# Rescheduling the hand-over from the recurrence to the expert phase: final residual adds, weight-load waits and pacing, drain of the last two units, PSUM bank rotation of the down projection

A Trainium2 kernel in raw Bass, reviewed for correctness before it was run.

## The reference

~~~python
import numpy as np
import jax
import jax.numpy as jnp
def _softmax(x, axis=-1):
    return jax.nn.softmax(x, axis=axis)
def _gelu(x):
    return jax.nn.gelu(x, approximate=True)
def _silu(x):
    return jax.nn.silu(x)
def _sigmoid(x):
    return jax.nn.sigmoid(x)
def _layernorm(x, axis=-1, eps=1e-05):
    m = jnp.mean(x, axis=axis, keepdims=True)
    v = jnp.var(x, axis=axis, keepdims=True)
    return (x - m) / jnp.sqrt(v + eps)
def _scatter_add(tgt, idx, src, axis=0):
    return tgt.at[idx].add(src)
def _segment_sum(src, seg, n):
    return jax.ops.segment_sum(src, seg, n)
kernel_name = 'mk_xattn_ffn_d1_seqx_r2_ccf6ff'
def setup_inputs(seed: int=0):
    np.random.seed(seed)
    _w = jnp.asarray
    def _rec_inputs():
        import jax
        import jax.numpy as jnp
        _rk = jax.random.key(seed)
        x = 0.0001212 + 1 * jax.random.normal(jax.random.fold_in(_rk, 1), (4, 1024, 1024), jnp.float32)
        _lenS = 1024 - jax.random.randint(jax.random.fold_in(_rk, 7), (4,), 0, max(1, 1024 // 4) + 1, jnp.int32)
        _lenS2 = 1024 - jax.random.randint(jax.random.fold_in(_rk, 8), (4,), 0, max(1, 1024 // 4) + 1, jnp.int32)
        _ctx_2048P = jax.random.normal(jax.random.fold_in(_rk, 11), (4, 16, 1024), jnp.float32)
        _ctx_2048c = jax.random.dirichlet(jax.random.fold_in(_rk, 511), 0.3 * jnp.ones((16,), jnp.float32), (4, 1024))
        _ctx_2048t = jnp.einsum('bsk,bkd->bsd', _ctx_2048c, _ctx_2048P)
        _ctx_2048t = _ctx_2048t * jax.lax.rsqrt(jnp.mean(jnp.square(_ctx_2048t)) + 1e-12) * 0.953939
        ctx_2048 = 0.000173663 + 1.0001 * (_ctx_2048t + 0.3 * jax.random.normal(jax.random.fold_in(_rk, 611), (4, 1024, 1024), jnp.float32))
        return (x, ctx_2048)
    x, ctx_2048 = _rec_inputs()
    def _L0_xattn_setup():
        import jax, jax.numpy as jnp
        import numpy as np
        B_DIM, T_DIM, C_DIM = (16, 512, 1024)
        def _wkv(w, u, k, v):
            Bn, Tn, Cn = k.shape
            NEG_INF = jnp.float32(-1e+38)
            def step(carry, kv_t):
                p, q, o = carry
                kt, vt = kv_t
                no = jnp.maximum(o, u + kt)
                A = jnp.exp(o - no)
                E = jnp.exp(u + kt - no)
                y = (A * p + E * vt) / (A * q + E)
                no2 = jnp.maximum(w + o, kt)
                A2 = jnp.exp(w + o - no2)
                E2 = jnp.exp(kt - no2)
                return ((A2 * p + E2 * vt, A2 * q + E2, no2), y)
            init = (jnp.zeros((Bn, Cn), k.dtype), jnp.zeros((Bn, Cn), k.dtype), jnp.full((Bn, Cn), NEG_INF, k.dtype))
            kT = jnp.moveaxis(k, 1, 0)
            vT = jnp.moveaxis(v, 1, 0)
            _, yT = jax.lax.scan(step, init, (kT, vT))
            return jnp.moveaxis(yT, 0, 1)
        key = jax.random.key(seed)
        k1, k2, k3, k4 = jax.random.split(key, 4)
        w = -jnp.exp(jax.random.normal(k1, (C_DIM,), jnp.float32))
        u = jax.random.normal(k2, (C_DIM,), jnp.float32)
        k = jax.random.normal(k3, (B_DIM, T_DIM, C_DIM), jnp.float32)
        v = jax.random.normal(k4, (B_DIM, T_DIM, C_DIM), jnp.float32)
        return {'B': B_DIM, 'T': T_DIM, 'C': C_DIM, 'w': w, 'u': u, 'k': k, 'v': v}
    _L0_xattn_all = _L0_xattn_setup()
    _L0_xattn_in = {k: v for k, v in _L0_xattn_all.items() if k in ('w', 'u')}
    del _L0_xattn_all
    def _L0_ffn_setup():
        import jax, jax.numpy as jnp
        import numpy as np
        B, S, D, E, FF, TOPK = (4, 1024, 1024, 8, 256, 2)
        key = jax.random.key(seed)
        k0, k1, k2, k3, k4 = jax.random.split(key, 5)
        x = jax.random.normal(k0, (B, S, D), dtype=jnp.float32)
        router_w = jax.random.normal(k1, (E, D), dtype=jnp.float32) * 0.02
        w1 = jax.random.normal(k2, (E, D, FF), dtype=jnp.float32) * 0.02
        w2 = jax.random.normal(k3, (E, FF, D), dtype=jnp.float32) * 0.02
        w3 = jax.random.normal(k4, (E, D, FF), dtype=jnp.float32) * 0.02
        return {'x': x, 'router_w': router_w, 'w1': w1, 'w2': w2, 'w3': w3}
    _L0_ffn_all = _L0_ffn_setup()
    _L0_ffn_in = {k: v for k, v in _L0_ffn_all.items() if k in ('router_w', 'w1', 'w2', 'w3')}
    del _L0_ffn_all
    return {'x': x, 'ctx_2048': ctx_2048, 'L0_xattn_w': _L0_xattn_in['w'], 'L0_xattn_u': _L0_xattn_in['u'], 'L0_ffn_router_w': _L0_ffn_in['router_w'], 'L0_ffn_w1': _L0_ffn_in['w1'], 'L0_ffn_w2': _L0_ffn_in['w2'], 'L0_ffn_w3': _L0_ffn_in['w3']}
def reference(x, ctx_2048, L0_xattn_w, L0_xattn_u, L0_ffn_router_w, L0_ffn_w1, L0_ffn_w2, L0_ffn_w3):
    import jax
    import jax.numpy as jnp
    def _L0_xattn_ref(B, T, C, w, u, k, v):
        import jax, jax.numpy as jnp
        import numpy as np
        B_DIM, T_DIM, C_DIM = (16, 512, 1024)
        def _wkv(w, u, k, v):
            Bn, Tn, Cn = k.shape
            NEG_INF = jnp.float32(-1e+38)
            def step(carry, kv_t):
                p, q, o = carry
                kt, vt = kv_t
                no = jnp.maximum(o, u + kt)
                A = jnp.exp(o - no)
                E = jnp.exp(u + kt - no)
                y = (A * p + E * vt) / (A * q + E)
                no2 = jnp.maximum(w + o, kt)
                A2 = jnp.exp(w + o - no2)
                E2 = jnp.exp(kt - no2)
                return ((A2 * p + E2 * vt, A2 * q + E2, no2), y)
            init = (jnp.zeros((Bn, Cn), k.dtype), jnp.zeros((Bn, Cn), k.dtype), jnp.full((Bn, Cn), NEG_INF, k.dtype))
            kT = jnp.moveaxis(k, 1, 0)
            vT = jnp.moveaxis(v, 1, 0)
            _, yT = jax.lax.scan(step, init, (kT, vT))
            return jnp.moveaxis(yT, 0, 1)
        return _wkv(w, u, k, v)
    def _L0_ffn_ref(x, router_w, w1, w2, w3):
        import jax, jax.numpy as jnp
        import numpy as np
        B, S, D, E, FF, TOPK = (4, 1024, 1024, 8, 256, 2)
        bsz, seq, dim = x.shape
        num_experts = router_w.shape[0]
        x_flat = x.reshape(-1, dim)
        expert_scores = x_flat @ router_w.T
        top_scores, selected = jax.lax.top_k(expert_scores, TOPK)
        top_scores = jax.nn.softmax(top_scores.astype(jnp.float32), axis=-1).astype(x.dtype)
        flat_expert_idx = selected.reshape(-1)
        num_tokens_per_expert = jnp.bincount(flat_expert_idx, length=num_experts)
        sorted_indices = jnp.argsort(flat_expert_idx, stable=True)
        scatter_indices = sorted_indices // TOPK
        x_gathered = x_flat[scatter_indices]
        scores_sorted = top_scores.reshape(-1)[sorted_indices]
        xb = x_gathered.astype(jnp.bfloat16)
        gs = num_tokens_per_expert.astype(jnp.int32)
        w1b = w1.astype(jnp.bfloat16)
        w2b = w2.astype(jnp.bfloat16)
        w3b = w3.astype(jnp.bfloat16)
        x1 = jax.lax.ragged_dot(xb, w1b, gs)
        x3 = jax.lax.ragged_dot(xb, w3b, gs)
        h = jax.nn.silu(x1) * x3
        routed = jax.lax.ragged_dot(h, w2b, gs).astype(x.dtype)
        weighted = routed * scores_sorted[:, None]
        out_flat = jnp.zeros_like(x_flat).at[scatter_indices].add(weighted)
        return out_flat.reshape(bsz, seq, dim)
    x = x + _L0_xattn_ref(4, 1024, 1024, L0_xattn_w, L0_xattn_u, _layernorm(x, axis=-1), ctx_2048)
    x = x + _L0_ffn_ref(_layernorm(x, axis=-1), L0_ffn_router_w, L0_ffn_w1, L0_ffn_w2, L0_ffn_w3)
    return x
_drawn_inputs = setup_inputs
def setup_inputs(seed=0):
    import zlib
    import numpy as np
    out = dict(_drawn_inputs(seed))
    spreads = {}
    factors = {}
    for name, (base, spread) in spreads.items():
        noise = np.random.default_rng([zlib.crc32(name.encode()), seed]).standard_normal(out[name].shape)
        drawn = base * np.exp(spread * noise) if base else spread * noise
        out[name] = jnp.asarray(drawn.astype(out[name].dtype))
    for name, factor in factors.items():
        out[name] = (out[name] * factor).astype(out[name].dtype)
    return out
~~~

## The kernel before

This version passed the check below.

Parts that the change does not touch are left out, as marked.

~~~python
from contextlib import ExitStack
import concourse.bass as bass
from concourse import mybir
ALU = mybir.AluOpType
ACT = mybir.ActivationFunctionType
AX_X = mybir.AxisListType.X
F32 = mybir.dt.float32
BF16 = mybir.dt.bfloat16
I32 = mybir.dt.int32
U32 = mybir.dt.uint32
P = 128
EPS = 1e-5
U_CAP = 50.0
DMA = 16
class Signal:
    def __init__(self, handle):
        self.handle, self.count = handle, 0
class Streams:
    def __init__(self, engines):
        self.lists = {e: [] for e in engines}
        self.passed = {}
    def put(self, engine, instruction, signal=None, by=1):
        self.lists[engine].append((instruction, signal, by))
        if signal is None:
            return None
        signal.count += by
        return signal, signal.count
    def wait(self, engine, *marks):
        for mark in marks:
# ... lines 30 to 43 left out
def wkv_moe(nc, x, ctx, decay, bonus, router, w1, w2, w3, out):
    B, T, D = x.shape
    E, _, FF = w1.shape
    TOPK = 2
    TOKENS = B * T
    UNIT = 512
    UT = UNIT // P
    UNITS = TOKENS // UNIT
    PER_ROW = T // UNIT
    J = D // P
    GROUPS = 2
    GT = TOKENS // GROUPS
    GTILES = GT // P
    GUNITS = UNITS // GROUPS
    KT = GT * TOPK // P + E - 1
    REGION = GT // P + 1
    GREG = E * REGION
    FC = FF // P
# ... lines 62 to 65 left out
    sorted_x = nc.dram_tensor("sorted_x", [GROUPS * GREG * P, D], BF16, kind="Internal").ap()
    expert_y = [nc.dram_tensor(f"expert_y{g}", [KT * P, D], BF16, kind="Internal").ap() for g in range(GROUPS)]
    residual = nc.dram_tensor("residual", [TOKENS, D], F32, kind="Internal").ap()
    with ExitStack() as stack:
        def sb(name, shape, dt):
            return stack.enter_context(nc.sbuf_tensor(name, shape, dt))
        def sig(name):
            return Signal(stack.enter_context(nc.semaphore(name)))
        w13_sb = sb("w13_sb", [P, E * J * 2 * FF], BF16)
        w2_sb = sb("w2_sb", [P, E * FC * D], BF16)
        XUNITS, NSLOTS = 3, 6
        XSLOTS = XUNITS * UT
# ... lines 78 to 80 left out
        ND = 3
# ... lines 82 to 87 left out
        LATE = UT * D * 2 // (J * 2 * FF)
        x_third = w13_sb[:, (E - LATE) * J * 2 * FF:].bitcast(F32).rearrange("p (i d) -> p i d", i=UT)
        assert UNITS % XUNITS == XUNITS - 1
        def x_unit(u):
            k = u % XUNITS
            return x_third if k == XUNITS - 1 else x_sb[:, k * UT:(k + 1) * UT, :]
        def x_tile(t):
            return x_unit(t // UT)[:, t % UT, :]
        ident = sb("ident", [P, P], F32)
        zero_b = sb("zero_b", [P, D], BF16)
# ... lines 98 to 136 left out
        TAB = GTILES * (1 + TOPK) + 4 * E + KT * (4 + 2 * E)
        tab = sb("tab", [P, TAB], F32)
        XS, YB, PICKS = 8, 4, NSLOTS // TOPK
# ... lines 140 to 150 left out
        CB = len(res_slots)
        bank = [stack.enter_context(nc.psum_tensor(f"bank{i}", [P, 512], F32)) for i in range(8)]
        ps_e, ps_b, ps_x, ps_v, ps_score, ps_small = bank[0], bank[1], bank[2:4], bank[4:6], bank[6], bank[7]
        s_const, s_setup_dma, s_setup_pe, s_setup_dve, s_setup_act = map(
            sig, ("s_const", "s_setup_dma", "s_setup_pe", "s_setup_dve", "s_setup_act"))
        s_x = [sig(f"s_x_in{i}") for i in range(XSLOTS)]
        s_v = [sig(f"s_v_in{i}") for i in range(2 * UT)]
        s_spill = [sig(f"s_spill{i}") for i in range(2)]
        s_stats, s_norm1, s_nmr1, s_exp, s_ev, s_ev_dve = map(
            sig, ("s_stats", "s_norm1", "s_nmr1", "s_exp", "s_ev", "s_ev_dve"))
        s_te, s_tv, s_tx, s_router, s_back = map(sig, ("s_te", "s_tv", "s_tx", "s_router", "s_back"))
        s_scan, s_den, s_num, s_log, s_inv, s_y, s_x1t, s_x1 = map(
            sig, ("s_scan", "s_den", "s_num", "s_log", "s_inv", "s_y", "s_x1t", "s_x1"))
        s_sum_xy, s_x1t_act = sig("s_sum_xy"), sig("s_x1t_act")
        s_route, s_norm2, s_nmr2, s_soft, s_weight, s_xn, s_rank = map(
            sig, ("s_route", "s_norm2", "s_nmr2", "s_soft", "s_weight", "s_xn", "s_rank"))
        s_scatter = [sig(f"s_scatter{i}") for i in range(NSLOTS)]
        s_pad, s_w13 = sig("s_pad"), sig("s_w13")
        s_w2 = sig("s_w2")
        s_table, s_total = sig("s_table"), sig("s_total")
        s_xs = [sig(f"s_xs{i}") for i in range(XS)]
        s_h, s_silu, s_gate, s_ht, s_htc, s_yp, s_ya, s_yd = map(
            sig, ("s_h", "s_silu", "s_gate", "s_ht", "s_htc", "s_yp", "s_ya", "s_yd"))
        s_yout = [sig(f"s_yout{i}") for i in range(YB)]
# ... lines 175 to 178 left out
        S = Streams(("sync", "gpsimd", "scalar", "vector", "tensor"))
        put, wait = S.put, S.wait
        def diagonal(tile, compare, fill):
            made = put("gpsimd", lambda g: g.memset(tile[:, :], 1.0 - fill), s_const)
            wait("gpsimd", made)
            return put("gpsimd", lambda g: g.affine_select(
                out=tile[:, :], in_=tile[:, :], compare_op=compare, fill=fill, base=0,
                pattern=[[-1, P]], channel_multiplier=1), s_const)
# ... lines 187 to 249 left out
        def load_w13(e, part):
            w = (w1, w3)[part]
            return put("gpsimd", lambda g: g.dma_start(
                w13[:, e, :, part * FF:(part + 1) * FF], w[e].rearrange("(c p) f -> p c f", p=P)), s_w13, DMA)
        def load_w2(e):
            return put("gpsimd", lambda g, e=e: g.dma_start(
                w2v[:, e, :, :], w2[e].rearrange("(c p) d -> p c d", p=P)), s_w2, DMA)
        x_in, v_in, stat, nrm, nmr, e_in, ev_in = {}, {}, {}, {}, {}, {}, {}
        te, tv, tx, den, num, inv, ym, x1t, x1m, routed_pe = {}, {}, {}, {}, {}, {}, {}, {}, {}, {}
        carried, scanned, added, spilled, squared, xn_m, scattered, copied_scores, route = (
            {}, {}, {}, {}, {}, {}, {}, {}, {})
        TENSOR_ADDS = (0, 1, 2, 3, 4, 5)
        N = UNITS * J
# ... lines 263 to 290 left out
        def half(h):
            return slice(h * D // 2, (h + 1) * D // 2)
        def exponential(t, h):
            u, i, k = t // UT, t % UT, t % XSLOTS
# ... lines 295 to 304 left out
        def turn(n):
            u, j = divmod(n, J)
            buf = ek_all[u % 2]
            for part, (dst, marks, free, done, s) in enumerate((
                    (ps_e, e_in, den.get(n - 1), te, s_te), (ps_v[n % 2], ev_in, num.get(n - 2), tv, s_tv))):
                wait("tensor", const, free)
                if j % (J // 2) == 0:
                    wait("tensor", *(marks[u * UT + i, j // (J // 2)] for i in range(UT)))
                for i in range(UT):
                    done[n] = put("tensor", lambda t, i=i, dst=dst, part=part: t.transpose(
                        dst[:, i * P:(i + 1) * P], buf[:, part, i, j * P:(j + 1) * P], ident[:, :]),
                        s if i == UT - 1 else None)
        def turn_x(n):
            u, j = divmod(n, J)
            wait("tensor", x1t.get(n - 2))
            for i in range(UT):
                tx[n] = put("tensor", lambda t, i=i: t.matmul(
                    ps_x[n % 2][:, i * P:(i + 1) * P], x_unit(u)[:, i, j * P:(j + 1) * P], ident[:, :],
                    is_transpose=True, start=(i == 0), stop=(i == UT - 1 and not on_tensor(n)),
                    skip_group_check=True), s_tx if i == UT - 1 else None)
        def scan_exp(n):
            if (n // J) % PER_ROW:
                carried[n] = put("vector", lambda v: v.tensor_copy(
                    scan_sb[:, n % 2, :, 0:1], state[:, n % J, :].unsqueeze(2)), s_scan)
            scan(n, 0, ps_e, te[n])
        def scan(n, part, src, turned_m):
            j, first = n % J, (n // J) % PER_ROW == 0
            sums = scan_sb[:, n % 2, part, :]
            wait("vector", turned_m, carried.get(n))
            if first:
                put("vector", lambda v: v.tensor_copy(sums[:, 0:1], src[:, 0:1]), s_scan)
            scanned[n, part] = put("vector", lambda v: v.tensor_tensor_scan(
                out=sums[:, 1:UNIT + 1], data0=decay_k[:, j:j + 1].to_broadcast([P, UNIT]), data1=src[:, :],
                initial=0.0 if first else sums[:, 0:1], op0=ALU.mult, op1=ALU.add), s_scan)
        def add_bonus(n, part, src, dst, signal):
            j = n % J
            wait("vector", scanned[n, part])
            return put("vector", lambda v: v.scalar_tensor_tensor(
                out=dst[:, n % ND, :], in0=src[:, :], scalar=bonus_k[:, j:j + 1],
                in1=scan_sb[:, n % 2, part, 0:UNIT], op0=ALU.mult, op1=ALU.add), signal)
        def make_den(n):
            scan(n, 1, ps_v[n % 2], tv[n])
            wait("vector", ym.get(n - ND))
            den[n] = add_bonus(n, 0, ps_e, den_sb, s_den)
        def make_num(n):
            wait("vector", added.get(n - ND))
            num[n] = add_bonus(n, 1, ps_v[n % 2], num_sb, s_num)
            if (n // J) % PER_ROW < PER_ROW - 1:
                put("vector", lambda v: v.tensor_copy(
                    state[:, n % J, :].unsqueeze(2), scan_sb[:, n % 2, :, UNIT:UNIT + 1]), s_scan)
        def divide(n):
            j = n % J
            wait("scalar", den[n])
            mark = put("scalar", lambda a: a.activation(den_sb[:, n % ND, :], den_sb[:, n % ND, :], ACT.Ln,
                                                        scale=scale_k[:, j:j + 1]), s_log)
            wait("scalar", mark)
            inv[n] = put("scalar", lambda a: a.activation(den_sb[:, n % ND, :], den_sb[:, n % ND, :], ACT.Exp,
                                                          bias=shift_k[:, j:j + 1], scale=-1.0), s_inv)
        def quotient(n):
            wait("gpsimd", inv[n], num[n])
            ym[n] = put("gpsimd", lambda g: g.tensor_tensor(num_sb[:, n % ND, :], num_sb[:, n % ND, :],
                                                            den_sb[:, n % ND, :], ALU.mult), s_y)
        def on_tensor(n):
            return (n + 2) % J in TENSOR_ADDS
        def add_residual(n):
            wait("vector", tx[n], ym[n], routed_pe.get(n - 2), router_summed, summed)
            x1t[n] = added[n] = put("vector", lambda v: v.tensor_tensor(
                x1t_sb[:, n % 2, :], ps_x[n % 2][:, :], num_sb[:, n % ND, :], ALU.add), s_x1t)
        def accumulate(n):
            wait("tensor", ym[n])
            added[n] = put("tensor", lambda t: t.matmul(
                ps_x[n % 2][:, :], ident[:, :], num_sb[:, n % ND, :], start=False, stop=True,
                skip_group_check=True), s_sum_xy)
        def keep_sum(n):
            wait("scalar", added[n], routed_pe.get(n - 2), summed)
            x1t[n] = put("scalar", lambda a: a.activation(x1t_sb[:, n % 2, :], ps_x[n % 2][:, :], ACT.Copy),
                         s_x1t_act)
        def turn_back(n):
            u, j = divmod(n, J)
            wait("tensor", x1t[n], x1m.get(n - 1))
            if j == 0:
                wait("tensor", copied_scores.get(u - 1))
            for i in range(UT):
                put("tensor", lambda t, i=i: t.matmul(
                    ps_score[:, i * R1:(i + 1) * R1], x1t_sb[:, n % 2, i * P:(i + 1) * P],
                    router_t[:, j, :], start=(j == 0 and i == 0), stop=(j == J - 1), skip_group_check=True))
            for i in range(UT):
                routed_pe[n] = put("tensor", lambda t, i=i: t.transpose(
                    ps_b[:, i * P:(i + 1) * P], x1t_sb[:, n % 2, i * P:(i + 1) * P], ident[:, :]),
                    s_back if i == UT - 1 else None)
        def keep_x1(n):
            u, j = divmod(n, J)
            wait("scalar", routed_pe[n])
            x1m[n] = put("scalar", lambda a: a.activation(
                x_unit(u)[:, :, j * P:(j + 1) * P],
                ps_b[:, :].rearrange("p (i c) -> p i c", i=UT), ACT.Copy), s_x1)
        def spill(u):
            wait("sync", x1m[u * J + J - 1])
            spilled[u] = put("sync", lambda s: s.dma_start(
                residual[u * UNIT:(u + 1) * UNIT, :].rearrange("(i p) d -> p i d", p=P), x_unit(u)),
                s_spill[u % 2], DMA)
        def second_mean(u):
            wait("vector", routed_pe[u * J + J - 1], xn_m.get((u - 1) * UT + UT - 1))
            copied_scores[u] = put("vector", lambda v: v.tensor_copy(
                sc_sb[:, :, :], ps_score[:, 0:UT * R1].rearrange("p (i e) -> p i e", i=UT)), s_route)
            wait("vector", copied_scores[u])
            route["mean", u] = put("vector", lambda v: v.tensor_scalar(negmean[:, :], sc_sb[:, :, E], -1.0 / D,
                                                                       None, ALU.mult), s_route)
        def square(t):
            u, i = divmod(t, UT)
            wait("scalar", x1m[u * J + J - 1], route["mean", u], scattered.get(t - NSLOTS))
            squared[t] = put("scalar", lambda a: a.activation(
                xn_sb[:, t % NSLOTS, :], x_tile(t), ACT.Square, bias=negmean[:, i:i + 1],
                accum_out=sumsq[:, i:i + 1]), s_norm2)
        def second_std(u):
            wait("scalar", squared[u * UT + UT - 1], route.get(("soft", u - 1)))
            if u == UNITS - 1:
                put("scalar", lambda a: a.preload_act_table_set("natural_log_exp_and_others"))
            mark = put("scalar", lambda a: a.activation(norm2[:, 0, :], sumsq[:, :], ACT.Ln, scale=1.0 / D,
                                                        bias=eps_sb[:, 0:1]), s_norm2)
            wait("scalar", mark)
# ... lines 426 to 546 left out
        def group_scattered(g):
            last = (g + 1) * GTILES
            return [scattered[t] for t in range(last - NSLOTS, last)]
        def table_steps(g):
            M = REGION - 1
            o = [0]
            def space(shape):
# ... lines 554 to 557 left out
                o[0] += size
                return a.rearrange("p (a b) -> p a b", b=shape[-1]) if len(shape) > 1 else a
            C = GTILES * TOPK
            steps, tiles, upto, one, kk, past, row, exp_, used, move, shift, products = (
                space((M,)), space((E,)), space((E,)), space((E,)), space((KT,)), space((KT, E)), space((KT,)),
                space((KT,)), space((KT,)), space((E,)), space((C,)), space((KT * E,)))
            over, same, prod = (products[:, 0:n * m].rearrange("p (a b) -> p a b", b=m)
                                for n, m in ((E, M), (C, E), (KT, E)))
            assert o[0] <= TAB
            made = []
            def constants():
                wait("gpsimd", route.get(("table", g - 1)), route["counted", g])
                put("gpsimd", lambda q: q.iota(steps, pattern=[[P, M]], base=0, channel_multiplier=0,
                                               allow_small_or_imprecise_dtypes=True), s_const)
                put("gpsimd", lambda q: q.memset(one, 1.0), s_const)
                made.append(put("gpsimd", lambda q: q.iota(kk, pattern=[[1, KT]], base=0, channel_multiplier=0,
                                                           allow_small_or_imprecise_dtypes=True), s_const))
            rows_i = place_i[:, g * GTILES:(g + 1) * GTILES, :].rearrange("p t k -> p (t k)")
            group_experts = expert_sb[:, g * GTILES:(g + 1) * GTILES, :].rearrange("p t k -> p (t k)")
            arithmetic = [
                lambda v: v.tensor_tensor(over, cnt_sb[:, g, :].unsqueeze(2).to_broadcast([P, E, M]),
                                          steps.unsqueeze(1).to_broadcast([P, E, M]), ALU.is_gt),
                lambda v: v.tensor_reduce(tiles, over, AX_X, ALU.add),
                lambda v: v.tensor_tensor_scan(out=upto, data0=one, data1=tiles, initial=0.0,
                                               op0=ALU.mult, op1=ALU.add),
                lambda v: v.tensor_tensor(past, kk.unsqueeze(2).to_broadcast([P, KT, E]),
                                          upto.unsqueeze(1).to_broadcast([P, KT, E]), ALU.is_ge),
                lambda v: v.tensor_reduce(exp_, past, AX_X, ALU.add),
                lambda v: v.tensor_tensor(move, upto, tiles, ALU.subtract),
                lambda v: v.scalar_tensor_tensor(out=move, in0=move, scalar=float(P), in1=region_row[:, g, :],
                                                 op0=ALU.mult, op1=ALU.subtract),
                lambda v: v.tensor_tensor(same, group_experts.unsqueeze(2).to_broadcast([P, C, E]),
                                          iota_e[:, :].unsqueeze(1).to_broadcast([P, C, E]), ALU.is_equal),
                lambda v: v.tensor_tensor(same, same, move.unsqueeze(1).to_broadcast([P, C, E]), ALU.mult),
                lambda v: v.tensor_reduce(shift, same, AX_X, ALU.add),
                lambda v: v.tensor_scalar(tiles, tiles, -1.0, float(REGION), ALU.mult, ALU.add),
                lambda v: v.tensor_tensor(prod, past, tiles.unsqueeze(1).to_broadcast([P, KT, E]), ALU.mult),
                lambda v: v.tensor_reduce(row, prod, AX_X, ALU.add),
                lambda v: v.tensor_tensor(row, row, kk, ALU.add),
                lambda v: v.tensor_scalar(used, exp_, float(E), None, ALU.is_lt),
                lambda v: v.tensor_tensor(row, row, used, ALU.mult),
                lambda v: v.tensor_scalar(table_i[:, g, 0, :], row, float(P), float(g * GREG * P),
                                          ALU.mult, ALU.add),
                lambda v: v.tensor_scalar(table_i[:, g, 1, :], exp_, float(E - 1), None, ALU.min)]
            def step(fn):
                wait("vector", made[0])
                route["table", g] = put("vector", fn, s_table)
                wait("vector", route["table", g])
            def shift_rows():
                wait("vector", *group_scattered(g))
                route["shifted", g] = put("vector", lambda v: v.tensor_tensor(rows_i, rows_i, shift, ALU.add),
                                          s_table)
            return [constants] + [lambda fn=fn: step(fn) for fn in arithmetic] + [shift_rows]
        xs_in, hm, sm, gm, htm, htcm, ypm, yam, ydm, yout = {}, {}, {}, {}, {}, {}, {}, {}, {}, {}
        W13_E, W2_E = J * 2 * FF, FC * D
        KTS = KT * GROUPS
        AHEAD = XS - 2
        UP_BANKS, TURN_BANKS = (ps_e, ps_v[0]), (ps_v[1], ps_x[0])
        DOWN_BANKS = (ps_b, ps_x[1]), (ps_score, ps_small)
        ROUTED = 3
        def all_of(signal):
            return signal, signal.count
        def down_banks(k):
            return DOWN_BANKS[k % 2 if k >= ROUTED else 0]
        def row_of(engine, k):
            g, kk = divmod(k, KT)
            return engine.value_load(table_i[0:1, g, 0, kk:kk + 1], min_val=0,
                                     max_val=(GROUPS * GREG - 1) * P)
        def load_sorted(k):
            g = k // KT
            wait("sync", route["table", g], route["pad", g], *group_scattered(g), tv[N - 1], hm.get(k - XS))
            xs_in[k] = put("sync", lambda s: s.dma_start_transpose(
                out=xs_sb[:, k % XS, :, :], in_=sorted_x[bass.ds(row_of(s, k), P), :]), s_xs[k % XS], DMA)
        expert_of = {}
        def gate_up(k):
            g, kk = divmod(k, KT)
            wait("tensor", route["table", g], *map(all_of, (s_w13, s_w2)), xs_in[k], num[N - 1], gm.get(k - 2))
            for c in range(J):
                def go(t, c=c):
                    if c == 0:
                        expert_of[k] = t.value_load(table_i[0:1, g, 1, kk:kk + 1], min_val=0, max_val=E - 1)
                    return t.matmul(UP_BANKS[k % 2][:, :], xs_sb[:, k % XS, c, :],
                                    w13_sb[:, bass.ds(expert_of[k] * W13_E + c * 2 * FF, 2 * FF)],
                                    start=(c == 0), stop=(c == J - 1))
                hm[k] = put("tensor", go, s_h if c == J - 1 else None)
        def gate(k):
            wait("scalar", hm[k], gm.get(k - 2), added[N - 3], added[N - 2])
            sm[k] = put("scalar", lambda a: a.activation(silu_sb[:, k % 2, :], UP_BANKS[k % 2][:, 0:FF], ACT.Silu), s_silu)
            wait("vector", sm[k], htm.get(k - 2))
            gm[k] = put("vector", lambda v: v.tensor_tensor(h_sb[:, k % 2, :], silu_sb[:, k % 2, :],
                                                            UP_BANKS[k % 2][:, FF:2 * FF], ALU.mult), s_gate)
        def turn_h(k):
            wait("tensor", gm[k], htcm.get(k - 2), x1t[N - 2])
            dst = TURN_BANKS[k % 2][:, :].bitcast(BF16)
            for c in range(FC):
                htm[k] = put("tensor", lambda t, c=c: t.transpose(dst[:, c * P:(c + 1) * P],
                                                                  h_sb[:, k % 2, c * P:(c + 1) * P], ident_b[:, :]),
                             s_ht if c == FC - 1 else None)
            wait("vector", htm[k], ypm.get(k - 2))
            htcm[k] = put("vector", lambda v: v.tensor_copy(ht_sb[:, k % 2, :], dst[:, 0:FF]), s_htc)
        def down(k):
            banks, former = down_banks(k), k - 1 if k < ROUTED else k - 2
            wait("tensor", htcm[k], x1m[N - 1], x1t[N - 1], yam.get(former), ydm.get(former))
            if k == ROUTED:
                wait("tensor", route["counted", GROUPS - 1], copied_scores[UNITS - 1])
            for half in range(2):
                for c in range(FC):
                    ypm[k] = put("tensor", lambda t, half=half, c=c: t.matmul(
                        banks[half][:, :], ht_sb[:, k % 2, c * P:(c + 1) * P],
                        w2_sb[:, bass.ds(expert_of[k] * W2_E + c * D + half * 512, 512)],
                        start=(c == 0), stop=(c == FC - 1)), s_yp if c == FC - 1 else None)
            wait("scalar", ypm[k], yout.get(k - YB))
            yam[k] = put("scalar", lambda a: a.activation(y_sb[:, k % YB, 0:512], banks[0][:, :],
                                                          ACT.Copy), s_ya)
            wait("vector", ypm[k], yout.get(k - YB))
            ydm[k] = put("vector", lambda v: v.tensor_copy(y_sb[:, k % YB, 512:D], banks[1][:, :]), s_yd)
        def store_rows(k):
            wait("sync", yam[k], ydm[k])
            yout[k] = put("sync", lambda s: s.dma_start(
                expert_y[k // KT][k % KT * P:(k % KT + 1) * P, :], y_sb[:, k % YB, :]),
                          s_yout[k % YB], DMA)
        res_in, picks, sums_m, outs = {}, {}, {}, {}
        KEPT = (UNITS - 2) * UT
        def res_slot(t):
            return res_slots[t % CB] if t < KEPT else x_tile(t)
        def load_residual(t):
            if t < KEPT:
                wait("sync", num[N - 1], ym[N - 1], routed_pe[N - 1], *spilled.values(), outs.get(t - CB))
                res_in[t] = put("sync", lambda s: s.dma_start(res_slot(t), residual[t * P:(t + 1) * P, :]),
                                s_res[t % CB], DMA)
        def pick(t):
            g = t // GTILES
            wait("gpsimd", *(yout[k] for k in range((g + 1) * KT - YB, (g + 1) * KT)), sums_m.get(t - PICKS),
                 route["shifted", g])
            if t < PICKS:
                wait("gpsimd", *group_scattered(GROUPS - 1))
            for k in range(TOPK):
                picks[t] = put("gpsimd", lambda q, k=k: q.indirect_dma_start(
                    out=pick_sb[:, t % PICKS, k, :], out_offset=None, in_=expert_y[g],
                    in_offset=bass.IndirectOffsetOnAxis(ap=place_i[:, t, k:k + 1], axis=0)), s_pick[t % PICKS], DMA)
        def add_rows(t):
            wait("vector", picks[t], res_in.get(t), route["soft", t // UT])
            if t == KEPT:
                wait("vector", *(xn_m[t] for t in range(KEPT, TOKENS // P)))
            for k in range(TOPK):
                sums_m[t] = put("vector", lambda v, k=k: v.scalar_tensor_tensor(
                    out=res_slot(t), in0=pick_sb[:, t % PICKS, k, :], scalar=weight_sb[:, t, k:k + 1],
                    in1=res_slot(t), op0=ALU.mult, op1=ALU.add), s_sum)
                wait("vector", sums_m[t])
            wait("scalar", sums_m[t])
            slot = t % CB if t < KEPT else CB + t % 2
            outs[t] = put("scalar", lambda a: a.dma_start(out_rows[t * P:(t + 1) * P, :], res_slot(t)),
                          s_out[slot], DMA)
        def expert_step(m):
            if m < KTS:
                gate_up(m)
                gate(m)
            if 0 <= m - 1 < KTS:
                turn_h(m - 1)
            if 0 <= m - 2 < KTS:
# ... lines 718 to 722 left out
        NORMED = (7, 7, 8, 9)
        SCATTERS = {j: 1 for j in range(8, 16)}
        PADS = {j: 1 for j in range(12, 12 + E)}
        def finish(u, j):
            t0 = u * UT
            if j == 4:
                if u < UNITS - 2:
                    spill(u)
                best_two(u)
# ... lines 732 to 735 left out
            if j == 6:
# ... lines 737 to 739 left out
                score_gap(u)
            if j == (6 if u == UNITS - 1 else 7):
                weights(u)
            for i, at in enumerate(NORMED):
                if j == at:
                    normed_row(t0 + i)
            if j == 8 and u % GUNITS == GUNITS - 1:
                count_group(u // GUNITS)
            if j == 9 and u % GUNITS == GUNITS - 1:
                pad_rows(u // GUNITS)
            if j == 7:
                places(u)
            for _ in range(SCATTERS.get(j, 0)):
                i, k = divmod(dispatched.setdefault(("scatters", u), 0), TOPK)
                scatter(t0 + i, k)
                dispatched["scatters", u] += 1
            if u % GUNITS == GUNITS - 1:
                for _ in range(PADS.get(j, 0)):
                    pad_expert(u // GUNITS, dispatched.setdefault(("pads", u), 0))
                    dispatched["pads", u] += 1
        EXPONENTIALS = (1, 2, 3, 4), (5, 6, 7, 8)
        def prepare(u, j):
            t0 = u * UT
            if j < UT:
                first_norm(t0 + j)
                first_std(t0 + j)
            for h in range(2):
                for i in range(UT):
                    if j == EXPONENTIALS[h][i]:
                        exponential(t0 + i, h)
                    if j == EXPONENTIALS[h][i] + 1:
                        weigh_ctx(t0 + i, h)
        for t in range(UT):
            load_x(t)
        for t in range(UT):
            load_ctx(t)
        for t in range(UT, 2 * UT):
            load_x(t)
        for t in range(UT, 2 * UT):
            load_ctx(t)
        for t in range(2 * UT, 3 * UT):
            load_x(t)
        for t in range(UT):
            first_norm(t)
            first_std(t)
            exponential(t, 0)
        for h in range(2):
            for t in range(UT):
                if h:
                    exponential(t, h)
                if t % 2 == 0 or h:
                    weigh_ctx(t, h)
                else:
                    weigh_ctx(t, h, "vector", s_ev_dve)
        late = [(e, part) for e in range(E - LATE) for part in range(2)]
        table = []
        last_weights = [lambda e=e: load_w2(e) for e in range(3)]
        last_weights += [lambda e=e, part=part: load_w13(e, part) for e in range(E - LATE, E) for part in range(2)]
        last_weights += [lambda e=e: load_w2(e) for e in range(3, E)]
        LATE_LOADS = (1, 2, 1, 2, 1, 2, 1, 2)
        FLUSH = 4
        for n in range(N + FLUSH):
            u, j = divmod(n, J)
            if n < N:
                turn(n)
                scan_exp(n)
            if u >= 1 and j == 3:
                second_mean(u - 1)
            if 0 <= n - 1 < N:
                quotient(n - 1)
            if 0 <= n - 2 < N:
                accumulate(n - 2) if on_tensor(n - 2) else add_residual(n - 2)
            if 0 <= n - 1 < N:
                turn_x(n - 1)
            if 0 <= n - 4 < N:
                keep_x1(n - 4)
            if 0 <= n - 3 < N:
                turn_back(n - 3)
            if n < N:
                make_den(n)
            for age in range(1, 4):
                if u >= age:
                    finish(u - age, j + (age - 1) * J)
            if u + 1 < UNITS:
                prepare(u + 1, j)
            if 1 <= u < UNITS:
                prepare(u, j + J)
            if 0 <= n - 2 < N and on_tensor(n - 2):
                keep_sum(n - 2)
            if n < N:
                make_num(n)
                divide(n)
            for i, at in enumerate(NORMED):
                v = u + 2 - at // J
                if j == at % J and 3 <= v < UNITS:
                    load_x(v * UT + i)
            if j == 1 and 2 <= u + 1 < UNITS:
                for i in range(UT):
                    load_ctx((u + 1) * UT + i)
            if late and n >= 2:
                load_w13(*late.pop(0))
            if u == UNITS - 1:
                wait("gpsimd", tv[u * J - 1])
                if j >= 2:
                    wait("gpsimd", xn_m[(UNITS - 2) * UT - 1], spilled[UNITS - 3])
                for _ in range(LATE_LOADS[j]):
                    last_weights.pop(0)()
            if n == (GUNITS + 1) * J + 2:
                table = table_steps(0)
            if table:
                table.pop(0)()
            if n == N:
                for k in range(AHEAD):
                    load_sorted(k)
            if n in (N, N + 1, N + FLUSH - 1):
                expert_step(min(n - N, 2))
        for m in range(FLUSH - 1, KTS + 3):
            for j in (2 * m - FLUSH + 2, 2 * m - FLUSH + 3):
                finish(UNITS - 2, j + J)
                finish(UNITS - 1, j)
            if m == KT // 2:
                table = table_steps(GROUPS - 1)
            if table:
                table.pop(0)()
                table.pop(0)() if table else None
            expert_step(m)
            if m == KT - 2:
                for t in range(CB):
                    load_residual(t)
            c, odd = divmod(m - KT - 3, 2)
            if c >= 0 and not odd and c < GTILES:
                pick(c)
            if c >= 1 and not odd and c - 1 < GTILES:
                add_rows(c - 1)
                load_residual(c - 1 + CB)
        for t in range(GTILES, TOKENS // P):
            pick(t)
            if t > GTILES:
                add_rows(t - 1)
                load_residual(t - 1 + CB)
        add_rows(TOKENS // P - 1)
        for s in (*s_out, *s_yout, *s_spill, *s_scatter, s_pad):
            wait("sync", (s, s.count))
        block = stack.enter_context(nc.Block())
        block.sync(lambda e: S.emit("sync", e))
        block.gpsimd(lambda e: S.emit("gpsimd", e))
        block.scalar(lambda e: S.emit("scalar", e))
        block.vector(lambda e: S.emit("vector", e))
        block.tensor(lambda e: S.emit("tensor", e))
_INS = ['x', 'ctx_2048', 'L0_xattn_w', 'L0_xattn_u', 'L0_ffn_router_w', 'L0_ffn_w1', 'L0_ffn_w2', 'L0_ffn_w3']
def kernel(**inputs):
    import numpy as _np
    import concourse.bacc as _bacc
    from concourse import mybir as _mybir
    from concourse.bass_utils import run_bass_kernel_spmd as _run
    nc = _bacc.Bacc("TRN2", target_bir_lowering=False, num_devices=1)
    arrays, args = {}, []
    for name in _INS:
        a = _np.ascontiguousarray(inputs[name])
        arrays[f"in_{name}_dram"] = a
        args.append(nc.dram_tensor(f"in_{name}_dram", a.shape, _mybir.dt.from_np(a.dtype), kind="ExternalInput").ap())
    out = nc.dram_tensor("out_0_dram", inputs['x'].shape, _mybir.dt.float32, kind="ExternalOutput").ap()
    wkv_moe(nc, *args, out)
    r = _run(nc, [arrays], core_ids=[0])
    return r.results[0]["out_0_dram"]
~~~

## The change

The change smooths the transition between the WKV recurrence and the expert matmuls. The last two residual adds move from the tensor engine to the vector engine, and the up projection waits only for its own weights while the down projection waits for w2. The remaining routing work of the last two units is spread over one step per expert tile instead of two. The down projection therefore stays on its single bank pair for longer before it starts to alternate with the score and rank banks.

~~~diff
--- before.py
+++ after.py
@@ -364,9 +364,9 @@
             wait("gpsimd", inv[n], num[n])
             ym[n] = put("gpsimd", lambda g: g.tensor_tensor(num_sb[:, n % ND, :], num_sb[:, n % ND, :],
                                                             den_sb[:, n % ND, :], ALU.mult), s_y)
         def on_tensor(n):
-            return (n + 2) % J in TENSOR_ADDS
+            return (n + 2) % J in TENSOR_ADDS and n < N - 2
         def add_residual(n):
             wait("vector", tx[n], ym[n], routed_pe.get(n - 2), router_summed, summed)
             x1t[n] = added[n] = put("vector", lambda v: v.tensor_tensor(
                 x1t_sb[:, n % 2, :], ps_x[n % 2][:, :], num_sb[:, n % ND, :], ALU.add), s_x1t)
@@ -613,9 +613,9 @@
         KTS = KT * GROUPS
         AHEAD = XS - 2
         UP_BANKS, TURN_BANKS = (ps_e, ps_v[0]), (ps_v[1], ps_x[0])
         DOWN_BANKS = (ps_b, ps_x[1]), (ps_score, ps_small)
-        ROUTED = 3
+        ROUTED = 8
         def all_of(signal):
             return signal, signal.count
         def down_banks(k):
             return DOWN_BANKS[k % 2 if k >= ROUTED else 0]
@@ -630,9 +630,9 @@
                 out=xs_sb[:, k % XS, :, :], in_=sorted_x[bass.ds(row_of(s, k), P), :]), s_xs[k % XS], DMA)
         expert_of = {}
         def gate_up(k):
             g, kk = divmod(k, KT)
-            wait("tensor", route["table", g], *map(all_of, (s_w13, s_w2)), xs_in[k], num[N - 1], gm.get(k - 2))
+            wait("tensor", route["table", g], all_of(s_w13), xs_in[k], num[N - 1], gm.get(k - 2))
             for c in range(J):
                 def go(t, c=c):
                     if c == 0:
                         expert_of[k] = t.value_load(table_i[0:1, g, 1, kk:kk + 1], min_val=0, max_val=E - 1)
@@ -656,9 +656,9 @@
             wait("vector", htm[k], ypm.get(k - 2))
             htcm[k] = put("vector", lambda v: v.tensor_copy(ht_sb[:, k % 2, :], dst[:, 0:FF]), s_htc)
         def down(k):
             banks, former = down_banks(k), k - 1 if k < ROUTED else k - 2
-            wait("tensor", htcm[k], x1m[N - 1], x1t[N - 1], yam.get(former), ydm.get(former))
+            wait("tensor", htcm[k], all_of(s_w2), x1m[N - 1], x1t[N - 1], yam.get(former), ydm.get(former))
             if k == ROUTED:
                 wait("tensor", route["counted", GROUPS - 1], copied_scores[UNITS - 1])
             for half in range(2):
                 for c in range(FC):
@@ -795,9 +795,9 @@
         table = []
         last_weights = [lambda e=e: load_w2(e) for e in range(3)]
         last_weights += [lambda e=e, part=part: load_w13(e, part) for e in range(E - LATE, E) for part in range(2)]
         last_weights += [lambda e=e: load_w2(e) for e in range(3, E)]
-        LATE_LOADS = (1, 2, 1, 2, 1, 2, 1, 2)
+        LATE_LOADS = (1, 1, 2, 2, 2, 2, 1, 1)
         FLUSH = 4
         for n in range(N + FLUSH):
             u, j = divmod(n, J)
             if n < N:
@@ -853,11 +853,10 @@
                     load_sorted(k)
             if n in (N, N + 1, N + FLUSH - 1):
                 expert_step(min(n - N, 2))
         for m in range(FLUSH - 1, KTS + 3):
-            for j in (2 * m - FLUSH + 2, 2 * m - FLUSH + 3):
-                finish(UNITS - 2, j + J)
-                finish(UNITS - 1, j)
+            finish(UNITS - 2, m + 1 + J)
+            finish(UNITS - 1, m + 1)
             if m == KT // 2:
                 table = table_steps(GROUPS - 1)
             if table:
                 table.pop(0)()
~~~

## The check

The check is the build for the chip, then a run in the instruction-level simulator with its race detector on. The run must end, and the outputs must be finite and agree with the reference within bounds. The ways it can end:

A. it passes
B. a data race: two accesses to the same memory (SBUF, PSUM or DRAM) that nothing orders, a PSUM bank conflict among them
C. a semaphore race: a wait that different increments can meet, or an increment or clear that is not ordered with a wait and can change what the wait sees
D. deadlock or hang: instructions wait on each other for ever, whether the build finds the cycle, the simulator stops, or the run times out
E. NaN or inf turns up in an output or on the way
F. wrong values: finite, but they differ from the reference by more than the check allows
G. a read of memory that was never written or still holds another tile's data, or an access out of bounds
H. the build refuses the kernel: no space, an operand or instruction that the hardware rules do not allow, or a check of the builder such as low-precision accumulation
I. the chip stops the program with an error

## The review, before the run

Sizes: N = 64, J = 8, KT = 39, KTS = 78, LATE = 2. In the tail, `expert_step(m)` builds `gate_up(m)`, `gate(m)`, `turn_h(m-1)`, `down(m-2)` in that order.

**Down-projection banks (least trust).** `down_banks(k)` returns `DOWN_BANKS[k % 2 if k >= ROUTED else 0]`, and `former` is `k - 1 if k < ROUTED else k - 2`.
- With the old `ROUTED = 3`, tile 3 was odd and went to pair 1, which no earlier tile had used. Tile 4 returned to pair 0, last used by tile 2, and waited for tile 2.
- With `ROUTED = 8`, tiles 0 to 7 use pair 0 (`ps_b`, `ps_x[1]`). Tile 8 is even, so it also uses pair 0, directly after tile 7. Its `former` is 6, so it waits for `yam[6]` and `ydm[6]`, not for `yam[7]` and `ydm[7]`.

Does another wait order `down(8)` behind tile 7's evacuation?
- Vector order at m = 9 is `gm[9]`, `htcm[8]`, `ydm[7]`. `down(8)` waits for `htcm[8]`, and `turn_h(9)` waits for `gm[9]`. Both precede `ydm[7]`.
- Scalar order at m = 9 is `sm[9]`, then `yam[7]`. The tensor engine sees scalar progress only through `gm[9]`, which covers `sm[9]`.
- `gate_up(10)` waits for `gm[8]` and `xs_in[10]`. With `AHEAD = 6`, that load should be queued around m = 4, before `store_rows(7)` waits on tile 7. The exact call is not shown.
- `route["counted", 1]` is built at m = 8 and `copied_scores[7]` at n = 67. Both are too early.

Nothing orders the `start=True` matmuls of tile 8 against the Copy from `ps_b` or the `tensor_copy` from `ps_x[1]` of tile 7. In time, the eight matmuls of `gate_up(10)` usually leave room for both reads. That is spacing, not a semaphore. The Trainium skill's PSUM page says a matmul write and an engine read in one bank and quadrant must be kept apart by synchronisation. A happens-before detector reports this pair.

**Final adds.** `on_tensor` is now false for 62 and 63. `turn_x` uses the same predicate, so it closes with `stop=True`, and `keep_sum` is skipped. `add_residual` sets both `x1t` and `added`, so the waits in `gate`, `turn_h` and `down` find their marks. `add_residual(63)` sits behind `gm[0]` in the vector queue. Its inputs `tx[63]`, `ym[63]` and `routed_pe[61]` do not need it, and `gate_up(0)` does not need `x1t[63]`. No cycle.

**Weights.** `LATE_LOADS` still sums to 12, matching 3 + 4 + 5 entries. The first late w13 load falls at j = 2, after the wait on `xn_m[23]` and `spilled[5]`; both exist by then. `gate_up` reads only w13, `down` waits for the full s_w2 count, and all loads are queued before n = 64. Full-count waits cannot be met by a subset of the DMAs.

**Tail pacing.** j = m + 1 starts at 4 for m = 3, directly after the main loop's 0 to 3. Unit 6 continues at 12. `pad_rows(1)` comes at m = 8, before `down(8)` at m = 10, so its mark exists. Scatters end at m = 14 and pads at m = 18, before `table_steps(1)` at m = 19. Its 20 steps finish at m = 28, before group 1's sorted loads, expected near m = 33.

**Score and rank banks.** Pair 1 is first written by tile 9, behind tile 8's wait for the counts and copied scores. Safe.

**Numerics.** The last two adds run as a vector fp32 add. No dtype or shape changes.

Chances: A 11%, B 79%, C 2%, D 3%, E 1%, F 2%, G 1%, H 1%, I 0%.

Forecast: B.

## The result

The version failed with a data race.

~~~text
PsumBankConflict: PSUM bank conflict (core 0): PE WRITE(bank1) and the earlier Activation READ(bank1) both use PSUM bank 1, partitions 0-31, and nothing orders them: the earlier instruction is Activation instruction #494 and engine PE is only synchronized with Activation instructions through #493. Two engines may not access one 2048-byte PSUM bank within the same 32-partition quadrant at the same time, reads included and whether or not their bytes overlap (here partitions 0-127 on Activation and 0-127 on PE): the bank is one single-ported RAM per partition and the hardware does not arbitrate. On trn2 the NEFF runs to completion and NRT reports TRAINIUM_NC_ERROR_TYPE_PSUM_COLLISION (NRT_EXEC_COMPLETED_WITH_ERR, code 1004), a colliding read can return corrupted data and a colliding Activation or DVE write is mostly dropped; measured for every pairing of a PE write, an Activation read or write and a DVE read or write in one block, clean across quadrants and across banks. Order the two with a semaphore wait, or put them on different banks. (neuron-cc's scheduler fences such pairs, in a pass concourse does not run; Tile serializes the accesses to each PSUM bank.)
Prior Instruction I-3651 : ACT Activation wait:S[s_yout3]>=16 out=[dt.bfloat16@ek_odd_set+11264:[[16384, 128], [1, 512]]] in=[dt.float32@bank1_set:[[512, 128], [1, 512]], 0, 1, 0] func=ActivationFunctionType.Copy  update:S[s_ya]++1
Current Instruction I-9281 :  PE Matmult out=[dt.float32@bank1_set:[[512, 128], [1, 512]]] in=[dt.bfloat16@w2_sb_set:R[PE_tmp_9279][[16384, 128], [1, 512]], dt.bfloat16@num_sb_set+2048:[[3072, 128], [1, 128]]] start_tensor_calc=True stop_tensor_calc=False tile_size=(128, 128) tile_position=(0, 0) 
~~~

## The repair

A later version passed the same check. Against the failing version:

~~~diff
--- before.py
+++ after.py
@@ -608,19 +608,19 @@
                 route["shifted", g] = put("vector", lambda v: v.tensor_tensor(rows_i, rows_i, shift, ALU.add),
                                           s_table)
             return [constants] + [lambda fn=fn: step(fn) for fn in arithmetic] + [shift_rows]
         xs_in, hm, sm, gm, htm, htcm, ypm, yam, ydm, yout = {}, {}, {}, {}, {}, {}, {}, {}, {}, {}
         W13_E, W2_E = J * 2 * FF, FC * D
         KTS = KT * GROUPS
         AHEAD = XS - 2
         UP_BANKS, TURN_BANKS = (ps_e, ps_v[0]), (ps_v[1], ps_x[0])
         DOWN_BANKS = (ps_b, ps_x[1]), (ps_score, ps_small)
-        ROUTED = 8
+        ROUTED = 7
         def all_of(signal):
             return signal, signal.count
         def down_banks(k):
             return DOWN_BANKS[k % 2 if k >= ROUTED else 0]
         def row_of(engine, k):
             g, kk = divmod(k, KT)
             return engine.value_load(table_i[0:1, g, 0, kk:kk + 1], min_val=0,
                                      max_val=(GROUPS * GREG - 1) * P)
         def load_sorted(k):
~~~

## Why

**The fault.** `ROUTED = 8` does not fit the two expressions that use it:

- `DOWN_BANKS[k % 2 if k >= ROUTED else 0]` puts tiles 0 to 7 on pair 0, which is `ps_b` and `ps_x[1]`. Tile 8 has `8 % 2 == 0`, so it also lands on pair 0.
- `k - 1 if k < ROUTED else k - 2` gives tile 8 the former tile 6. The last user of pair 0 is tile 7.

The wait on `yam.get(former), ydm.get(former)` therefore protects the wrong tile. With the old value 3, tile 3 was odd and moved to pair 1. Tile 4 returned to pair 0, whose last user was tile 2, and waited for tile 2. The rule "wait two back" holds at the switch only when `ROUTED` is odd.

**How the message comes about.** The earlier instruction waits `S[s_yout3]>=16` and updates `s_ya`, so it is a `yam` Copy out of `ps_b` (`bank[1]`). The signal `s_yout[k % YB]` with `YB = 4` gives slot 3 to tiles 3, 7, 11 and so on. Tile 3 waits for `yout.get(-1)`, which is nothing. Tile 7 waits for the first store of slot 3, which is 16, so the reader is tile 7. The next writer of bank 1 in code order is `down(8)`. The reported matmul, with `start_tensor_calc=True` and weights from `w2_sb`, fits its first one.

At m = 9 the scalar engine gets `sm[9]` and then `yam[7]`. At m = 10 `turn_h(9)` makes the tensor engine wait for `gm[9]`, which covers `sm[9]` and stops one Copy short. This agrees with "only synchronized with Activation instructions through #493", with the Copy as #494. That #493 is `sm[9]` is read from the code; the message does not name it.

The vector engine's `ydm[7]` from `ps_x[1]` (`bank[3]`) is unordered against tile 8's second half for the same reason. The tool stopped at bank 1, so no run shows that second pair.

**The repair.** The single line `ROUTED = 7` removes the fault.

- Tiles 0 to 6 stay on pair 0, and each after tile 0 waits for the tile before it.
- Tile 7 is odd, so it takes pair 1, which no earlier expert tile has used. It waits for `route["counted", GROUPS - 1]` and `copied_scores[UNITS - 1]`. `down(7)` is built at m = 9, after the count mark is made at m = 8.
- Tile 8 takes pair 0 again, last used by tile 6, which is exactly its former. From there the tiles alternate.

This is a cure, because tile 8's wait now names the true previous user of pair 0. Changing the condition to `k - 1 if k <= ROUTED` should also cure it for an even value (not run).

`ROUTED` cannot simply return to 3 under the new pacing. `down(3)` is built at m = 5 and would look up a count mark that is made only at m = 8.

**Not involved.** The `on_tensor` limit, the split waits on `s_w13` and `s_w2`, `LATE_LOADS` and the one-step pacing are untouched by the repair. The repaired version passed with all of them.

## On a chip

It could do harm on a chip: the Trainium skill's PSUM page says that a matmul write and a ScalarE or VectorE read in one bank and quadrant at once raise `PSUM_COLLISION` (status 1004) and that the colliding reads mostly return wrong data. Whether tile 8's write and tile 7's read would really overlap depends on timing, since the matmuls of `gate_up(10)` come before `down(8)` on the tensor engine; no chip run is shown.

## The review in hindsight

The review was right, and the tool named one of the two conflicts it predicted, the one on `ps_b`. The deciding step was to evaluate both expressions at the boundary with real numbers: "Tile 8 is even, so it also uses pair 0, directly after tile 7. Its `former` is 6".

It then looked for a transitive order and found that the tensor engine "sees scalar progress only through `gm[9]`, which covers `sm[9]`". That matches the tool's gap between #493 and #494.

Two points have less behind them. The place of `load_sorted(10)` in the sync queue was an estimate, because its call is not printed; the tool's report agrees with it. The claim that the matmuls of `gate_up(10)` "usually leave room for both reads" is a timing estimate that no run supports, though the forecast did not rest on it.

The review left the parity rule implicit. Saying that any odd `ROUTED` keeps the pair and the former in step would have pointed straight at the repair.

## What to carry to other kernels

When a constant marks the switch from one buffer to alternating buffers, evaluate the buffer index and the wait's index at the last tile before it, the first at it and the next two. The wait must cover the tile that last used that same buffer; a "two back" rule depends on the parity of the switch point. Where the direct wait is wrong, follow the other waits to the exact instruction they cover, since an order that ends one instruction before the reader gives no protection to a PSUM bank.
